# A change to a kernel

A Trainium2 kernel in raw Bass. Each change is traced through the code before it is run; then its result is given, and at the end why.

## The inputs

The reference program's inputs, by name, type and shape:

~~~text
x: float32 [50000, 160]
src: int32 [50000]
dst: int32 [50000]
edge_attr_10: float32 [50000, 10]
edge_attr_4: float32 [50000, 4]
edge_attr_8: float32 [50000, 8]
node_vec1: float32 [50000, 1]
L0_gnn_W1_s: float32 [64, 64]
L0_gnn_W1_v: float32 [32, 32]
L0_gnn_fc_w1: float32 [8, 64]
L0_gnn_fc_b1: float32 [64]
L0_gnn_fc_w2: float32 [64, 192]
L0_gnn_fc_b2: float32 [192]
L0_gnn_W2_s: float32 [96, 96]
L0_gnn_W2_v: float32 [96, 32]
L0_gnn_Wsc_s: float32 [64, 96]
L0_gnn_Wsc_v: float32 [32, 32]
L1_gnn_W_si0: float32 [64, 64]
L1_gnn_W_si1: float32 [32, 32]
L1_gnn_W_l1_0: float32 [64, 64]
L1_gnn_W_l1_1: float32 [32, 32]
L1_gnn_W_l2_00: float32 [64, 64]
L1_gnn_W_l2_10: float32 [32, 64]
L1_gnn_W_l2_01: float32 [64, 32]
L1_gnn_W_l2_11: float32 [32, 32]
L1_gnn_W_fc1: float32 [10, 100]
L1_gnn_W_fc2: float32 [100, 192]
~~~

## The kernel

This version passes the check below. Parts that the changes do not touch are left out, as marked.

~~~python
from contextlib import ExitStack
import numpy as np
import concourse.bass as bass
from concourse import mybir
F32 = mybir.dt.float32
I32 = mybir.dt.int32
BF16 = mybir.dt.bfloat16
ALU = mybir.AluOpType
ACT = mybir.ActivationFunctionType
AX = mybir.AxisListType
N = 50000
E = 50000
P = 128
MUL0, MUL1 = 64, 32
VEC = 3 * MUL1
D = MUL0 + VEC
SW = MUL0 + MUL1
# ... lines 18 to 20 left out
NT = 100
TILES = N // NT
PAIR = 2
NB = TILES // PAIR
RING = 8
ROW = 392
EP = P * ROW
CHUNKS = EP // P
REC = 6
LISTED = 512
TC = LISTED // P
EPS = 1e-5
PARTS = 3
HALF = P // PAIR
# ... lines 35 to 37 left out
HN = PARTS_X * NT
AHEAD, BEHIND = 3, 9
# ... lines 40 to 45 stand in the diff
    def __init__(self, n, m, uses, slot, half, tiles, serial):
        self.n, self.m, self.uses, self.slot, self.half, self.tiles, self.serial = n, m, uses, slot, half, tiles, serial
    def freed(self, depth):
        return self.n if self.serial else self.n - depth + 1
# ... lines 50 to 55 left out
def run_steps(step, count, begin=0):
# ... lines 57 to 65 left out
def hold(eng, sem, count):
    if isinstance(count, int) and count <= 0:
        return
    eng.wait_ge(sem, count)
def wait_apart(eng, sem, count, passed):
    if isinstance(count, int) and count <= 0:
        return
# ... lines 73 to 83 stand in the diff
            return ctx.enter_context(nc.sbuf_tensor(name, shape, dt))
        def ps(name, shape, dt=F32):
            return ctx.enter_context(nc.psum_tensor(name, shape, dt))
        def sem(name):
            return ctx.enter_context(nc.semaphore(name))
        ident = sb("ident", [P, P])
        iota_n = sb("iota_n", [P, PAIR, NT])
        neghalf = sb("neghalf", [P, 2 * PAIR])
# ... lines 92 to 97 stand in the diff
        win = sb("win", [P, S1, PAIR, REC], I32)
        starts = sb("starts", [TC, P], I32)
        tile_i = sb("tile_i", [P, TC], I32)
        bound = sb("bound", [P, 2 * TC])
        full = sb("full", [P, 2 * TC])
        low = sb("low", [P, 2 * TC])
        steps = sb("steps", [P, CHUNKS])
        ones = sb("ones", [P, P])
# ... lines 106 to 116 stand in the diff
        st = sb("st", [P, 2, 2, PAIR, 6])
        mv = sb("mv", [P, 2, 2, PAIR, 2])
# ... lines 119 to 128 left out
        ev = sb("ev", [P, S1, PAIR, 2, D])
# ... lines 130 to 135 left out
        pw = sb("pw", [P, PAIR, MUL0])
        qv = sb("qv", [P, PAIR, 3, MUL1])
        tv = sb("tv", [P, 2, PAIR, MUL1])
        msg = sb("msg", [P, 2, PAIR, 4, SW])
# ... lines 140 to 145 left out
        a_sb = sb("a_sb", [NT, TILES])
        long_a = sb("long_a", [NT, 1])
        hT_ps = ps("hT_ps", [P, PAIR, 512])
        xw_ps = ps("xw_ps", [P, PAIR, 512])
        agg_ps = ps("agg_ps", [P, PAIR, 512])
# ... lines 151 to 158 stand in the diff
    ident, iota_n, neghalf, zeros = v["ident"], v["iota_n"], v["neghalf"], v["zeros"]
    xn, xg, ee_sb, b2_parts, one_rows = v["xn"], v["xg"], v["ee_sb"], v["b2_parts"], v["one_rows"]
    dst_rows, dst_next, row_last = v["dst_rows"], v["dst_next"], v["row_last"]
    ee, ee_parts, fc1_parts = v["ee"], v["ee_parts"], v["fc1_parts"]
    long_tab, starts, agg_ps = v["long_tab"], v["starts"], v["agg_ps"]
    nf = ee[0].shape[0]
    e_buf = v["ev"][:, :, :, :, :].rearrange("p s j k c -> p (s j k c)")[:, 0:nf * ROW].rearrange("p (f r) -> p f r", r=ROW)
    e_parts = (v["hT"][:, :, :].rearrange("p s c -> p (s c)")[:, 0:PARTS * nf * ROW // 2].bitcast(BF16)
               .rearrange("p (g r) -> p g r", r=ROW))
    tile_i, bound, full, low, steps, ones, upper = (v[k] for k in ("tile_i", "bound", "full", "low", "steps", "ones", "upper"))
    iv = sb("iv", [P, 4 * P], I32)
    step_i = sb("step_i", [P, CHUNKS], I32)
    last_i = sb("last_i", [P, P], I32)
# ... lines 172 to 178 stand in the diff
    dflt = sb("dflt", [LISTED // 32, 32, 4], I32)
    w_parts = sb("w_parts", [nf + 1, PARTS, wts["fc1_0"].shape[1]], BF16)
# ... lines 181 to 191 stand in the diff
    s_w = sem("s_w")
    s_vec = v["s_vec"]
# ... lines 194 to 200 left out
    with nc.Block() as block:
        @block.sync
        def _(sp):
            sp.dma_start(last_i[:, :], row_last.partition_broadcast(P)).then_inc(s_last, 16)
            sp.dma_start(e_buf[:, :, :], ee[0].rearrange("f (p r) -> p f r", p=P)).then_inc(s_ee, 16)
            sp.dma_start(d_i[:, 0, :], dst_rows).then_inc(s_order, 16)
            sp.dma_start(d_i[:, 1, :], dst_next).then_inc(s_order, 16)
            for name in w:
                sp.dma_start(w[name][:, :], wts[name]).then_inc(s_w, 16)
            sp.dma_start(v["a_sb"][:, :], v["node_a"]).then_inc(s_w, 16)
            sp.wait_ge(s_iota, 5)
# ... lines 212 to 226 stand in the diff
                    hold(act, s_rest, 2 * (g - 1) + k + 1)
                    act.copy(e_parts[:, g * nf + k * nf // 2:g * nf + (k + 1) * nf // 2, :], e_buf[:, eh[k], :]).then_inc(s_cast, 1)
            act.wait_ge(s_wparts, 1)
            for g in range(PARTS):
                for i in range(PARTS):
                    at = (g * PARTS + i) * nf
                    act.dma_start(fc1_parts[at:at + nf, :], w_parts[0:nf, g, :]).then_inc(s_stack, 16)
                at = PARTS * PARTS * nf + g
                act.dma_start(fc1_parts[at:at + 1, :], w_parts[nf:nf + 1, g, :]).then_inc(s_stack, 16)
                for j in range(PAIR):
                    act.dma_start(b2_parts[j * HALF + g:j * HALF + g + 1, :], b_parts[:, g, :]).then_inc(s_stack, 16)
        @block.gpsimd
        def _(pool):
            pool.iota(tile_i[:, :], pattern=[[P, TC]], base=0, channel_multiplier=1).then_inc(s_iota, 1)
            pool.memset(one_rows[:, :], 1.0).then_inc(s_ones, 1)
# ... lines 242 to 257 left out
        def _(dve):
            def link(ins):
                count[0] += 1
                ins.then_inc(s_vec, 1)
                dve.wait_ge(s_vec, count[0])
# ... lines 263 to 300 left out
            ins.then_inc(s_wparts, 1)
# ... lines 302 to 304 left out
            for name, scale in (*((f"out{k}_0", agg0) for k in range(BLOCKS)), *((f"out{k}_1", agg1) for k in range(BLOCKS)),
                                ("fc1_1", 1 / np.sqrt(10.0))):
                dve.tensor_scalar(w[name][:, :], w[name][:, :], float(scale), None, ALU.mult)
            for name, scale in (("fc2_0", 1.0), ("fc2_1", np.sqrt(2.0) / np.sqrt(100.0))):
                ins = dve.tensor_scalar(w[name][:, :], w[name][:, :], float(scale), None, ALU.mult)
# ... lines 310 to 315 stand in the diff
                link(dve.tensor_scalar(scr[:, k % 2, :], found_i[:, k, :], bound[:, k:k + 1], 0.0, ALU.is_lt, ALU.add,
                                       accum_out=part[:, k:k + 1]))
            link(dve.scalar_tensor_tensor(out=low[:, :], in0=full[:, :], scalar=float(ROW), in1=part[:, :],
# ... lines 319 to 321 left out
            dve.tensor_scalar(low[:, :], low[:, :], ok[:, 0:1], None, ALU.mult).then_inc(s_to_pe, 1)
# ... lines 323 to 325 left out
        def _(pe):
            pe.wait_ge(s_to_pe, 1)
# ... lines 328 to 333 stand in the diff
        self.tile_i, self.bound, self.low, self.steps, self.ones, self.upper, self.ok = (
            v[k] for k in ("tile_i", "bound", "low", "steps", "ones", "upper", "ok"))
        self.scr = sb("scr_long", [P, CHUNKS])
        self.num = sb("num", [P, TC])
        self.chunks = sb("chunks", [P, TC])
        self.flag = sb("flag", [P, TC])
        self.pos = sb("pos", [P, TC])
        self.run = sb("run", [P, TC + 1])
        self.rec = sb("rec", [P, TC, 4])
        self.rec_i = sb("rec_i", [P, TC, 4], I32)
        self.pos_i = sb("pos_i", [P, TC], I32)
        self.tot_i = sb("tot_i", [P, 1], I32)
        self.s_list = v["s_list"]
        self.s_vec, self.links, self.s_to_pe, self.s_from_pe = v["s_vec"], v["links"], v["s_to_pe"], v["s_from_pe"]
        self.s_rec = sem("s_rec")
        self.s_scat = sem("s_scat")
        self.s_table = sem("s_table")
        self.table = v["ev"][P - 1:P].rearrange("p s j k c -> p (s j k c)")[:, 0:4 * LISTED + 1].bitcast(I32)
    def vector(self, dve):
        count = self.links
        def link(ins):
            count[0] += 1
            ins.then_inc(self.s_vec, 1)
            dve.wait_ge(self.s_vec, count[0])
        low, num, chunks, flag, pos, run, rec, bound, ok = self.low, self.num, self.chunks, self.flag, self.pos, self.run, self.rec, self.bound, self.ok
        link(dve.tensor_tensor(num[:, :], low[:, TC:2 * TC], low[:, 0:TC], ALU.subtract))
        for k in range(TC):
            link(dve.tensor_scalar(self.scr[:, :], self.steps[:, :], num[:, k:k + 1], 0.0, ALU.is_lt, ALU.add,
                                   accum_out=chunks[:, k:k + 1]))
        link(dve.tensor_scalar(chunks[:, :], chunks[:, :], -float(CHUNKS), ok[:, 0:1], ALU.add, ALU.mult))
        link(dve.tensor_scalar(chunks[:, :], chunks[:, :], float(CHUNKS), None, ALU.add))
        link(dve.tensor_scalar(flag[:, :], chunks[:, :], 1.5, None, ALU.is_gt))
        link(dve.tensor_scalar(pos[:, :], bound[:, 0:TC], float(N) - 0.5, None, ALU.is_lt))
        dve.tensor_tensor(flag[:, :], flag[:, :], pos[:, :], ALU.mult).then_inc(self.s_to_pe, 1)
        dve.wait_ge(self.s_from_pe, 3)
        link(dve.memset(run[:, 0:1], 0.0))
        for k in range(TC):
            link(dve.tensor_tensor(run[:, k + 1:k + 2], run[:, k:k + 1], self.agg_ps[:, 1, P + k:P + k + 1], ALU.add))
        link(dve.tensor_tensor(pos[:, :], run[:, 0:TC], self.agg_ps[:, 1, 0:TC], ALU.add))
        link(dve.tensor_scalar(pos[:, :], pos[:, :], -2.0 * LISTED, None, ALU.add))
        link(dve.tensor_tensor(pos[:, :], pos[:, :], flag[:, :], ALU.mult))
        link(dve.tensor_scalar(pos[:, :], pos[:, :], 2.0 * LISTED, None, ALU.add))
        dve.tensor_copy(self.pos_i[:, :], pos[:, :])
        link(dve.tensor_scalar(run[:, TC:TC + 1], run[:, TC:TC + 1], 1.0, None, ALU.max))
        dve.tensor_copy(self.tot_i[:, :], run[:, TC:TC + 1])
        dve.tensor_copy(rec[:, :, 0], self.tile_i[:, :])
        dve.tensor_copy(rec[:, :, 1], low[:, 0:TC])
        dve.tensor_copy(rec[:, :, 2], chunks[:, :])
        link(dve.tensor_copy(rec[:, :, 3], bound[:, 0:TC]))
        dve.tensor_copy(self.rec_i[:, :, :], rec[:, :, :]).then_inc(self.s_rec, 1)
# ... lines 384 to 387 left out
    def sync(self, sp):
        sp.wait_ge(self.s_rec, 1)
        sp.dma_start(self.long_num, self.tot_i[0:1, :]).then_inc(self.s_list, 16)
# ... lines 391 to 396 left out
    def copy_list(self, sp):
        sp.wait_ge(self.s_list, 32)
        sp.wait_ge(self.s_scat, 16 * TC)
        sp.dma_start(self.table[:, 0:4 * LISTED], self.long_tab.rearrange("a b -> (a b)").unsqueeze(0)).then_inc(self.s_table, 16)
        sp.dma_start(self.table[:, 4 * LISTED:4 * LISTED + 1], self.long_num).then_inc(self.s_table, 16)
    def count(self, eng):
        eng.wait_ge(self.s_table, 32)
# ... lines 404 to 406 left out
def one_layer(nc, ctx, layer, node_rows, edge_rows, new_dram, v):
    first = layer == 0
    w = {k[:-1]: t for k, t in v["w"].items() if k.endswith(str(layer))}
    ident, iota_n, neghalf, zeros = v["ident"], v["iota_n"], v["neghalf"], v["zeros"]
    win, starts, ee_sb, xg, xn, xo = v["win"], v["starts"], v["ee_sb"], v["xg"], v["xn"], v["xo"]
    st, mv, ve, rs, nmr, he, hn, she = v["st"], v["mv"], v["ve"], v["rs"], v["nmr"], v["he"], v["hn"], v["she"]
    hT, hid, xw_sb, pw, qv, tv, msg = v["hT"], v["hid"], v["xw_sb"], v["pw"], v["qv"], v["tv"], v["msg"]
# ... lines 414 to 420 stand in the diff
    if first:
        hid_ps = out_ps[:, 0, 2 * SW:2 * SW + P]
        w_ps = xw_ps[:, :, 0:xw]
    else:
        hid_ps = xw_ps[:, 1, 0:PAIR * P].rearrange("p (j e) -> p j e", j=PAIR)
        w_ps = xw_ps[:, 0, 0:PAIR * WN].rearrange("p (j c) -> p j c", j=PAIR)
# ... lines 427 to 437 stand in the diff
    long_tiles = v["long_tiles"]
    outw = SW if first else MUL0
    def sem(name):
        return ctx.enter_context(nc.semaphore(f"{name}{layer}"))
    def sem_first(name):
        return sem(name) if first else None
    win_in = v["win_sems"][layer]
    xn_in = [sem(f"xn_in{k}_") for k in range(S1)]
    xg_in = [sem(f"xg_in{k}_") for k in range(S1)]
    stored = [sem(f"stored{k}_") for k in range(S1)]
# ... lines 448 to 473 left out
    pw_ready = sem("pw_ready")
# ... lines 475 to 480 stand in the diff
    sel_ready = sem("sel_ready")
    agg_done = sem("agg_done")
# ... lines 483 to 487 left out
    rows_ready = sem("rows_ready")
# ... lines 489 to 494 left out
    def harmonics(t):
        return she[:, t.slot, 0:t.tiles, :] if first else win[:, t.slot, 0:t.tiles, 2:REC].bitcast(F32)
    def rows_of(dram, t):
        return dram[bass.ds(t.n * (PAIR * NT), PAIR * NT), :].rearrange("(j p) c -> p j c", p=NT)
    def in_parts(row):
        return row.rearrange("p (c m) -> p c m", c=PARTS_X)
    def wait_hT(eng, done, t, behind):
        eng.wait_ge(done, t.n + 1 if t.serial else min(t.n + behind + 1, NB))
    def second_pass(eng, n_long, load, chunk, finish):
        q = eng.alloc_register(f"chunks_before{layer}")
        eng.reg_mov(q, 0)
        with eng.Fori(0, n_long) as f:
            n_chunks = long_tiles.field(eng, f, 2, 1, CHUNKS)
            record = load(f)
# ... lines 509 to 512 left out
            done = eng.snap(q, min_val=1, max_val=TILES * CHUNKS)
            finish(Turn(done + (NB - 1), f + NB, done - 1, RING, 0, 1, True), record, f)
    def store_rows(eng, t):
# ... lines 516 to 531 stand in the diff
                if first:
                    hold(sp, she_ready, t.freed(RING))
# ... lines 534 to 539 stand in the diff
                if (u := T(LIST_AT)) and first and u.n == 0:
                    long_tiles.sync(sp)
                if (u := T(LIST_AT)) and first and u.n == LIST_AT:
                    long_tiles.copy_list(sp)
                if t:
# ... lines 545 to 550 left out
                        load_tile(t, j, first_edge[j])
                    if first:
# ... lines 553 to 562 stand in the diff
            n_long = run_steps(step, lambda: long_tiles.count(sp), -AHEAD if first else 0)
            edge = sp.alloc_register(f"edge{layer}")
            def load(f):
                tile = long_tiles.field(sp, f, 0, 0, TILES - 1)
                start = long_tiles.field(sp, f, 1, 0, EP - P)
                sp.reg_mov(edge, start)
# ... lines 569 to 576 stand in the diff
                sp.wait_ge(agg_done, t.n)
                load_waits(t)
                load_tile(t, 0, sp.snap(edge, min_val=0, max_val=EP - P))
                sp.reg_add(edge, edge, P)
                if first:
                    sp.dma_start(xn[0:NT, t.slot, 0, 0:D], node_rows[bass.ds(tile * NT, NT), :]).then_inc(xn_in[t.slot], 16)
            def finish(t, record, f):
                for k in range(RING):
                    sp.wait_ge(stored[k], per_store * len(range(k, NB, RING)))
                sp.wait_ge(ev_ready if first else rows_ready, t.m * PAIR + PAIR if first else t.m + 1)
# ... lines 587 to 604 stand in the diff
            def gather(t):
                wait_apart(pool, win_in[t.slot], (t.uses + 1) * (32 * t.tiles), passed)
                wait_apart(pool, he_ready if first else msg_ready, t.freed(RING), passed)
# ... lines 608 to 628 left out
            def step(T):
# ... lines 630 to 647 left out
        def _(dve):
# ... lines 649 to 664 left out
            def edge_h(t):
# ... lines 666 to 670 left out
                dve.tensor_tensor(he[:, t.half, :, 0:b, :], xg[:, t.slot, 0:b, :].rearrange(parts, c=PARTS_X), mean,
                                  ALU.subtract).then_inc(he_ready, 1)
            def residual(t):
# ... lines 674 to 677 left out
                parts = "p j (c m) -> p j c m"
                dve.tensor_tensor(xo[0:NT, t.slot, 0:b, :].rearrange(parts, c=PARTS_X), xn[0:NT, t.slot, 0:b, :].rearrange(parts, c=PARTS_X),
# ... lines 680 to 686 stand in the diff
                                  ALU.add).then_inc(base_added, 1)
            def scales(t):
# ... lines 689 to 691 left out
                dve.scalar_tensor_tensor(out=nmr[:, t.half, 0:b], in0=mv[:, t.half, 1, 0:b, 0], scalar=-1.0,
                                         in1=rs[:, t.half, 1, 0:b], op0=ALU.mult, op1=ALU.mult).then_inc(nmr_ready, 1)
                r = rs[:, t.half, 0, 0:b]
                hold(dve, scaled_ready, t.freed(RING))
                dve.tensor_tensor(she[:, t.slot, 0:b, :], win[:, t.slot, 0:b, 2:REC].bitcast(F32), r.unsqueeze(2).to_broadcast([P, b, 4]),
                                  ALU.mult).then_inc(she_ready, 1)
            def one_hot(t):
                b = t.tiles
                dve.wait_ge(win_in[t.slot], (t.uses + 1) * (32 * b))
                hold(dve, agg_done, t.freed(2))
                if t.serial:
                    dve.wait_ge(base_set, t.m - (NB - 1))
                    dve.tensor_copy(dst_f[:, :], win[:, t.slot, 0, 1:2]).then_inc(dst_ready, 1)
                    dve.wait_ge(dst_ready, t.uses + 1)
                    ins = dve.tensor_scalar(sel[:, t.half, 0, :], iota_n[:, 0, :], dst_f[:, 0:1], base[:, 0:1], ALU.subtract, ALU.is_equal)
                else:
                    rows = win[:, t.slot, 0:b, 1:2].to_broadcast([P, b, NT])
                    ins = dve.scalar_tensor_tensor(out=sel[:, t.half, 0:b, :], in0=iota_n[:, 0:b, :], scalar=float(t.n * PAIR * NT), in1=rows,
                                                   op0=ALU.add, op1=ALU.is_equal)
                ins.then_inc(sel_ready, 1)
            def operands(t):
# ... lines 713 to 717 left out
                e1 = harmonics(t)[:, :, 1:4].unsqueeze(3)
                return b, x_s, x_v, wt, e1
            def products(t):
                b, x_s, x_v, wt, e1 = operands(t)
                dve.wait_ge(xw_copied, t.n + 1)
                if first:
                    dve.wait_ge(she_ready, t.n + 1)
# ... lines 725 to 736 stand in the diff
                b, x_s, x_v, wt, e1 = operands(t)
                dve.wait_ge(scaled_ready, t.n + 1)
# ... lines 739 to 744 left out
                dve.tensor_tensor(msg[:, t.half, 0:b, 0, MUL0:SW], tv[:, 1, 0:b, :], wt[:, :, W_VV:W_SS],
                                  ALU.mult).then_inc(msg_ready, 1)
            def gated_vectors(t):
# ... lines 748 to 751 left out
                dve.tensor_tensor(g[:, :, SW:2 * SW].rearrange("p j (c m) -> p j c m", c=3),
                                  o[:, :, SW:2 * SW].rearrange("p j (c m) -> p j c m", c=3),
                                  g[:, :, 0:MUL1].unsqueeze(2).to_broadcast([NT, b, 3, MUL1]), ALU.mult).then_inc(gated_ready, 1)
            def new_rows(t):
                b = t.tiles
                if first:
# ... lines 758 to 760 left out
                    dve.tensor_tensor(xo[0:NT, t.slot, 0:b, 0:D], xo[0:NT, t.slot, 0:b, 0:D], g[:, :, MUL1:2 * SW],
                                      ALU.add).then_inc(rows_ready, 1)
                else:
                    dve.wait_ge(out_done, t.m + 1)
                    dve.wait_ge(base_added, t.m + 1)
                    for j in range(b):
                        ins = dve.scalar_tensor_tensor(out=xo[0:NT, t.slot, j, 0:D], in0=rows_ps[t.half][0:NT, j, :],
# ... lines 768 to 788 left out
            def step(T):
# ... lines 790 to 811 left out
                    one_hot(t)
                if (t := T(0)) and first:
# ... lines 814 to 819 stand in the diff
            def load(f):
                dve.wait_ge(base_in, f * 32 + 32)
                dve.tensor_scalar(base[:, 0:1], base_i[:, :], -1.0, None, ALU.mult).then_inc(base_set, 1)
# ... lines 823 to 846 left out
        def _(act):
# ... lines 848 to 855 left out
            def node_h(t):
# ... lines 857 to 859 left out
                for j in range(t.tiles):
                    ins = act.activation(hn[0:NT, t.half, :, j, :], in_parts(xn[0:NT, t.slot, j, :]), ACT.Relu, bias=nmr[0:NT, t.half, j:j + 1],
                                         scale=rs[0:NT, t.half, 1, j:j + 1])
                ins.then_inc(hn_ready, 1)
            def copy_hT(t):
# ... lines 865 to 869 left out
                act.copy(hT[:, t.slot, HE + NT:HE + HN], far_ps).then_inc(hT_copied, 1)
            def copy_xw(t):
# ... lines 872 to 874 left out
                if first:
                    act.copy(xw_sb[:, t.half, 0:b, 0:D + W_SS], xw_ps[:, 0:b, 0:D + W_SS]).then_inc(xw_copied, 1)
                    act.wait_ge(she_ready, t.n + 1)
                else:
                    act.copy(xw_sb[:, t.half, 0:b, D:D + W_SS], w_ps[:, 0:b, 0:W_SS]).then_inc(xw_copied, 1)
                    act.wait_ge(win_in[t.slot], (t.uses + 1) * (32 * b))
                for j in range(b):
# ... lines 882 to 887 stand in the diff
                    act.wait_ge(agg_closed, t.m - (NB - 1))
                else:
                    act.wait_ge(agg_done, t.n + 1)
# ... lines 891 to 893 left out
            def gates(t):
                if not first:
                    return
                b = t.tiles
                act.wait_ge(out_done, t.m + 1)
# ... lines 899 to 907 stand in the diff
                for j in range(t.tiles):
                    ins = act.activation(h2[:, :, j, :], in_parts(xo[0:NT, t.slot, j, :]), ACT.Relu, bias=nmr2[:, t.half, j:j + 1],
                                         scale=rs2[:, t.half, j:j + 1])
                ins.then_inc(h2_ready, 1)
            def copy_hT2(t):
# ... lines 913 to 916 left out
                act.copy(hT2[:, :], hT2_ps).then_inc(hT2_copied, 1)
            def scale_pre(t):
                act.wait_ge(pre_done, t.m + 1)
                for j in reversed(range(t.tiles)):
# ... lines 921 to 932 stand in the diff
                    node_h(t)
# ... lines 934 to 938 left out
                    copy_xw(t)
                if t := T(1):
# ... lines 941 to 948 stand in the diff
                if first:
# ... lines 950 to 955 stand in the diff
                if first:
# ... lines 957 to 962 left out
        def _(pe):
# ... lines 964 to 980 left out
            def radial(t):
                pe.wait_ge(win_in[t.slot], (t.uses + 1) * (32 * t.tiles))
                hold(pe, hid_ready, t.freed(1))
                if first:
# ... lines 985 to 993 stand in the diff
                    pe.wait_ge(hT_copied, t.n + 1)
# ... lines 995 to 1011 left out
                ins.then_inc(xw_done, 1)
# ... lines 1013 to 1018 stand in the diff
                for j in range(t.tiles):
# ... lines 1020 to 1022 left out
                ins.then_inc(agg_done, 1)
            def outputs(t):
                pe.wait_ge(aggT_copied, t.m + 1)
                hold(pe, rows_ready, t.freed_m(deep))
                if first:
                    pe.wait_ge(hid_ready, t.n + 1 if t.serial else min(t.n + BESIDE, NB))
                rows = rows_ps[0 if first else t.half]
# ... lines 1030 to 1061 left out
            def step(T):
# ... lines 1063 to 1096 left out
def kernel(**inputs):
# ... lines 1098 to 1101 left out
    def rows(v):
        return v.reshape(-1, MUL1, 3).transpose(0, 2, 1).reshape(-1, VEC)
# ... lines 1104 to 1109 left out
    edge_rec = np.zeros((EP, REC), np.int32)
# ... lines 1111 to 1120 left out
    for layer, name in enumerate(("edge_attr_8", "edge_attr_10")):
# ... lines 1122 to 1127 left out
        return np.concatenate([t, t], axis=0)
    def out_blocks(layer, scalars, vectors):
# ... lines 1130 to 1132 left out
        for c in range(3):
            t[(c + 1) * SW:(c + 2) * SW, outw + c * MUL1:outw + (c + 1) * MUL1] = vectors
        return {f"out{k}_{layer}": t[k * P:(k + 1) * P, c0:c1] for k, (c0, c1) in enumerate(out_cols(outw))}
# ... lines 1136 to 1145 stand in the diff
        return np.concatenate([m[:, MUL0:SW], m[:, :MUL0]], axis=1)
    g0 = {k[7:]: v for k, v in a.items() if k.startswith("L0_gnn_")}
    g1 = {k[7:]: v for k, v in a.items() if k.startswith("L1_gnn_")}
    weights = {
        "fc1_0": beside(np.concatenate([g0["fc_w1"], g0["fc_b1"][None]], axis=0)),
        "fc2_0": by_use(np.concatenate([g0["fc_w2"], g0["fc_w2"]], axis=0)), "b2_0": by_use(g0["fc_b2"][None]),
# ... lines 1152 to 1158 stand in the diff
    }
    arrays.update(weights)
# ... lines 1161 to 1172 left out
~~~

## The check

Each version is built for the chip and then run in the instruction-level simulator with its race detector on. The run must end, and the outputs must be finite and agree with the reference within bounds. A version can fail by a data race, a semaphore race, a deadlock, NaN or inf, wrong values, a read of memory that it has not written, or a refusal by the build. The simulator fills memory that was never written with NaN and refuses most reads of bytes that still belong to an earlier tile.

## Change 1, to the kernel above

~~~diff
--- before.py
+++ after.py
@@ -40,6 +40,8 @@
 PRE = 8
 BESIDE = 4
 LIST_AT = 40
+FEATS = 2
+STAGES = 4
 COUNT_AT = 3 * LIST_AT
 LAST = 6
 class Turn:
@@ -73,11 +75,11 @@
     eng.wait_ge(sem, count)
     eng.sem_inc(passed, 1)
 def build(nc, x, node_a, node_col, edge_rec, dst_rows, dst_next, row_last, ee, wts, out):
-    xmid = nc.dram_tensor("xmid", [N, D], F32, kind="Internal").ap()
-    sources = nc.dram_tensor("sources", [2, N, D], F32, kind="Internal").ap()
+    middle = nc.dram_tensor("middle", [N, 2, D], F32, kind="Internal").ap()
+    sources = nc.dram_tensor("sources", [N, D], F32, kind="Internal").ap()
     long_tab = nc.dram_tensor("long_tab", [LISTED, 4], I32, kind="Internal").ap()
     nf = ee[0].shape[0]
-    ee_parts = nc.dram_tensor("ee_parts", [PARTS * nf, EP], BF16, kind="Internal").ap()
+    ee_parts = [nc.dram_tensor(f"ee_parts{k}", [PARTS * e.shape[0], EP], BF16, kind="Internal").ap() for k, e in enumerate(ee)]
     long_num = nc.dram_tensor("long_num", [1, 1], I32, kind="Internal").ap()
     with ExitStack() as ctx:
         def sb(name, shape, dt=F32):
@@ -92,6 +94,9 @@
         zeros = sb("zeros", [P, 4 * P])
         w = {name: sb("w_" + name, list(ap.shape)) for name, ap in wts.items()}
         fc1_parts = sb("fc1_parts", [PARTS * PARTS * nf + PARTS, wts["fc1_0"].shape[1]], BF16)
+        nf1 = ee[1].shape[0]
+        fc1_parts1 = sb("fc1_parts1", [PARTS * PARTS * nf1, wts["fc1_1"].shape[1]], BF16)
+        w_parts1 = sb("w_parts1", [nf1, PARTS, wts["fc1_1"].shape[1]], BF16)
         one_rows = sb("one_rows", [P, P], BF16)
         b2_parts = sb("b2_parts", [P, WN], BF16)
         S1 = RING + 1
@@ -106,11 +111,13 @@
         upper = sb("upper", [P, P])
         ok = sb("ok", [P, 1])
         s_list = sem("s_list")
+        s_ee, s_cast, s_rest, s_parts, s_wparts = (sem(n) for n in ("s_ee", "s_cast", "s_rest", "s_parts", "s_wparts"))
+        found_i = sb("found_i", [P, 2 * TC, ROW], I32)
         s_vec = sem("s_vec")
         s_to_pe = sem("s_to_pe")
         s_from_pe = sem("s_from_pe")
         links = [0]
-        ee_sb = sb("ee_sb", [SW, S1, PAIR, 2 * P], BF16)
+        ee_sb = sb("ee_sb", [SW, S1, PAIR, P], BF16)
         xg = sb("xg", [P, S1, PAIR, XW])
         xn = sb("xn", [P, S1, PAIR, XW])
         xo = sb("xo", [P, S1, PAIR, XW])
@@ -151,8 +158,9 @@
         out_ps = ps("out_ps", [P, PAIR, 512])
         setup(nc, ctx, sb, sem, dict(locals()))
         long_tiles = LongTiles(nc, sb, sem, dict(locals()))
+        second_features = SecondFeatures(nc, sb, sem, dict(locals()))
         win_sems = [[sem(f"win_in{k}_{layer}") for k in range(S1)] for layer in range(2)]
-        for layer, (node_rows, edge_rows, new_dram) in enumerate([(x, x, xmid), (xmid, sources[0], out)]):
+        for layer, (node_rows, edge_rows, new_dram) in enumerate([(x, x, middle[:, 0, :]), (middle, sources, out)]):
             one_layer(nc, ctx, layer, node_rows, edge_rows, new_dram, dict(locals()))
 def setup(nc, ctx, sb, sem, v):
     w, wts = v["w"], v["wts"]
@@ -172,7 +180,7 @@
     d_i = sb("d_i", [P, 2, ROW], I32)
     scr = sb("scr", [P, 2, ROW])
     full_i = sb("full_i", [P, 2 * TC], I32)
-    found_i = sb("found_i", [P, 2 * TC, ROW], I32)
+    found_i = v["found_i"]
     part = sb("part", [P, 2 * TC])
     bad = sb("bad", [P, 1])
     ok = v["ok"]
@@ -181,11 +189,11 @@
     b_parts = sb("b_parts", [1, PARTS, WN], BF16)
     s_last = sem("s_last")
     s_order = sem("s_order")
-    s_ee = sem("s_ee")
-    s_cast = sem("s_cast")
-    s_rest = sem("s_rest")
-    s_parts = sem("s_parts")
-    s_wparts = sem("s_wparts")
+    s_ee = v["s_ee"]
+    s_cast = v["s_cast"]
+    s_rest = v["s_rest"]
+    s_parts = v["s_parts"]
+    s_wparts = v["s_wparts"]
     s_stack = sem("s_stack")
     s_iota = sem("s_iota")
     s_ones = sem("s_ones")
@@ -212,15 +220,15 @@
             sp.dma_start(long_tab.rearrange("(a b) c -> a b c", b=32), dflt[:, :, :]).then_inc(s_list, 16)
             for g in range(PARTS):
                 sp.wait_ge(s_cast, 2 * (g + 1))
-                sp.dma_start(ee_parts[g * nf:(g + 1) * nf, :].rearrange("f (p r) -> p f r", p=P), e_parts[:, g * nf:(g + 1) * nf, :]).then_inc(s_parts, 16)
+                sp.dma_start(ee_parts[0][g * nf:(g + 1) * nf, :].rearrange("f (p r) -> p f r", p=P), e_parts[:, g * nf:(g + 1) * nf, :]).then_inc(s_parts, 16)
             sp.wait_ge(s_list, 16)
             sp.wait_ge(s_parts, 16 * PARTS)
             sp.wait_ge(s_stack, 16 * (PARTS * PARTS + PARTS + PARTS * PAIR))
         @block.scalar
         def _(act):
             act.wait_ge(s_ones, 1)
-            act.copy(ee_sb[:, :, :, :].rearrange("p s j (h e) -> p (s j h) e", h=2),
-                     one_rows[0:SW, :].unsqueeze(1).to_broadcast([SW, 2 * PAIR * (RING + 1), P]))
+            act.copy(ee_sb[:, :, :, :].rearrange("p s j e -> p (s j) e"),
+                     one_rows[0:SW, :].unsqueeze(1).to_broadcast([SW, PAIR * (RING + 1), P]))
             act.wait_ge(s_ee, 16)
             for g in range(PARTS):
                 for k in range(2):
@@ -310,6 +318,12 @@
             link(ins)
             for name in ("fc2_0", "fc2_1"):
                 dve.tensor_scalar(w[name][:, W_VV:W_SS], w[name][:, W_VV:W_SS], float(r3), None, ALU.mult)
+            for g in range(PARTS):
+                ins = dve.tensor_copy(v["w_parts1"][:, g, :], w["fc1_1"][:, :])
+                if g < PARTS - 1:
+                    link(ins)
+                    link(dve.tensor_tensor(w["fc1_1"][:, :], w["fc1_1"][:, :], v["w_parts1"][:, g, :], ALU.subtract))
+            ins.then_inc(s_wparts, 1)
             remainder(1)
             for k in range(2 * TC):
                 dve.wait_ge(s_found[k // TC], 16 * TC)
@@ -328,6 +342,60 @@
             pe.matmul(agg_ps[:, 0, 0:1], ones[:, :], bad[:, :], start=True, stop=True).then_inc(s_from_pe, 1)
             pe.wait_ge(s_to_pe, 2)
             pe.transpose(agg_ps[0:TC, 1, 0:P], low[:, 0:TC], ident[:, :]).then_inc(s_from_pe, 1)
+class SecondFeatures:
+    def __init__(self, nc, sb, sem, v):
+        self.ee, self.parts_out, self.fc1, self.w_parts = v["ee"][1], v["ee_parts"][1], v["fc1_parts1"], v["w_parts1"]
+        self.nf = self.ee.shape[0]
+        self.e = v["found_i"][:, :, :].bitcast(F32).rearrange("p (b f) r -> p b f r", f=FEATS)
+        self.part = sb("part1", [P, STAGES, PARTS, FEATS, ROW], BF16)
+        self.s_ee, self.s_cast, self.s_rest, self.s_parts, self.s_wparts = (v[k] for k in ("s_ee", "s_cast", "s_rest", "s_parts", "s_wparts"))
+        self.cast0, self.rest0, self.parts0 = 2 * PARTS, 2 * (PARTS - 1), 16 * PARTS
+        self.n = self.nf // FEATS
+    def rows(self, c):
+        return slice(c * FEATS, (c + 1) * FEATS)
+    def casts(self, c, g):
+        return self.cast0 + sum(min(max(c + g - q, 0), self.n) for q in range(PARTS)) + sum(1 for q in range(g + 1) if 0 <= c + g - q < self.n)
+    def rests(self, c, g):
+        return self.rest0 + sum(min(max(c + g - q, 0), self.n) for q in range(PARTS - 1)) + sum(1 for q in range(g + 1) if 0 <= c + g - q < self.n)
+    def sync(self, sp, step):
+        if 0 <= step < self.n:
+            c = step
+            sp.wait_ge(self.s_ee, 16 * (c + 1))
+            if c >= STAGES:
+                sp.wait_ge(self.s_cast, self.casts(c - STAGES, PARTS - 1))
+            sp.dma_start(self.e[:, c % STAGES, :, :], self.ee[self.rows(c), :].rearrange("f (p r) -> p f r", p=P)).then_inc(self.s_ee, 16)
+        if 0 <= step - STAGES < self.n:
+            c = step - STAGES
+            sp.wait_ge(self.s_cast, self.casts(c, PARTS - 1))
+            for g in range(PARTS):
+                to = self.parts_out[g * self.nf + c * FEATS:g * self.nf + (c + 1) * FEATS, :].rearrange("f (p r) -> p f r", p=P)
+                sp.dma_start(to, self.part[:, c % STAGES, g, :, :]).then_inc(self.s_parts, 16)
+        if step == STAGES + self.n:
+            sp.wait_ge(self.s_wparts, 2)
+            for g in range(PARTS):
+                for i in range(PARTS):
+                    at = (g * PARTS + i) * self.nf
+                    sp.dma_start(self.fc1[at:at + self.nf, :], self.w_parts[:, g, :]).then_inc(self.s_parts, 16)
+    def scalar(self, act, step):
+        for g in range(PARTS):
+            c = step - 1 - g
+            if 0 <= c < self.n:
+                if g == 0:
+                    act.wait_ge(self.s_ee, 16 * (c + 2))
+                    if c >= STAGES:
+                        act.wait_ge(self.s_parts, self.parts0 + 16 * PARTS * (c - STAGES + 1))
+                else:
+                    act.wait_ge(self.s_rest, self.rests(c, g - 1))
+                act.copy(self.part[:, c % STAGES, g, :, :], self.e[:, c % STAGES, :, :]).then_inc(self.s_cast, 1)
+    def vector(self, dve, step):
+        for g in range(PARTS - 1):
+            c = step - 1 - g
+            if 0 <= c < self.n:
+                dve.wait_ge(self.s_cast, self.casts(c, g))
+                e = self.e[:, c % STAGES, :, :]
+                dve.tensor_tensor(e, e, self.part[:, c % STAGES, g, :, :], ALU.subtract).then_inc(self.s_rest, 1)
+    def stored(self, sp):
+        sp.wait_ge(self.s_parts, self.parts0 + 16 * PARTS * (self.n + PARTS))
 class LongTiles:
     def __init__(self, nc, sb, sem, v):
         self.agg_ps, self.long_tab, self.long_num = v["agg_ps"], v["long_tab"], v["long_num"]
@@ -414,7 +482,7 @@
     base, base_i, sel, aggT, fe = v["base"], v["base_i"], v["sel"], v["aggT"], v["fe"]
     st2, mv2, ve2, rs2, nmr2, h2, hT2, ev = (v[k] for k in ("st2", "mv2", "ve2", "rs2", "nmr2", "h2", "hT2", "ev"))
     hT_ps, xw_ps, agg_ps, out_ps = v["hT_ps"], v["xw_ps"], v["agg_ps"], v["out_ps"]
-    sources, a_sb, long_a, node_col = v["sources"], v["a_sb"], v["long_a"], v["node_col"]
+    made, a_sb, long_a, node_col = (v["sources"], v["middle"][:, 1, :]), v["a_sb"], v["long_a"], v["node_col"]
     xw = D + WN
     pre_ps = hT_ps[:, :, 0:2 * D].rearrange("p j (k c) -> p j k c", k=2)
     near_ps, far_ps, hT2_ps = hT_ps[:, 0, 0:HE + NT], hT_ps[:, 1, 0:2 * NT], hT_ps[:, 1, 2 * NT:2 * NT + HN]
@@ -427,11 +495,11 @@
     sums_ps = [agg_ps, agg_ps if first else hT_ps]
     rows_ps = [out_ps] if first else [out_ps[:, h, 0:PAIR * D].rearrange("p (j c) -> p j c", j=PAIR) for h in range(2)]
     deep = 1 if first else 2
-    edge_rec, long_tab, long_num, ee = v["edge_rec"], v["long_tab"], v["long_num"], v["ee_parts"] if layer == 0 else v["ee"][1]
+    edge_rec, long_tab, long_num, ee = v["edge_rec"], v["long_tab"], v["long_num"], v["ee_parts"][layer]
     nrow = ee.shape[0]
-    krad = PARTS * nrow + PARTS if first else SW
-    ee_all = ee_sb[:, :, :, 0:P] if first else ee_sb[:, :, :, :].bitcast(F32)
-    fc1 = v["fc1_parts"] if first else w["fc1_"]
+    krad = PARTS * nrow + PARTS if first else PARTS * nrow
+    fc1 = v["fc1_parts" if first else "fc1_parts1"]
+    second_features = v["second_features"]
     hidden = 64 if first else 100
     one_rows, b2_parts = v["one_rows"], v["b2_parts"]
     S1 = RING + 1
@@ -475,6 +543,7 @@
     qv_ready = sem("qv_ready")
     tv_ready = sem("tv_ready")
     msg_ready = sem("msg_ready")
+    spread_ready = None if first else sem("spread_ready")
     base_set = sem("base_set")
     dst_ready = sem("dst_ready")
     dst_f = v["dst_f"]
@@ -516,16 +585,14 @@
         eng.wait_ge(ev_ready, t.m * PAIR + PAIR)
         eng.dma_start(rows_of(new_dram, t), xo[0:NT, t.slot, :, 0:D]).then_inc(stored[t.slot], 16)
         for k in range(2):
-            eng.dma_start(rows_of(sources[k], t), ev[0:NT, t.slot, :, k, :]).then_inc(stored[t.slot], 16)
+            eng.dma_start(rows_of(made[k], t), ev[0:NT, t.slot, :, k, :]).then_inc(stored[t.slot], 16)
     with nc.Block() as block:
         @block.sync
         def _(sp):
             def load_tile(t, j, start):
                 sp.dma_start(win[:, t.slot, j, :], edge_rec[bass.ds(start, P), :]).then_inc(win_in[t.slot], 16)
-                rows = ee[:, bass.ds(start, P)]
-                if first:
-                    rows = rows.unsqueeze(0).to_broadcast([PARTS, nrow, P])
-                sp.dma_start(ee_all[0:PARTS * nrow if first else nrow, t.slot, j, :], rows).then_inc(win_in[t.slot], 16)
+                rows = ee[:, bass.ds(start, P)].unsqueeze(0).to_broadcast([PARTS, nrow, P])
+                sp.dma_start(ee_sb[0:PARTS * nrow, t.slot, j, :], rows).then_inc(win_in[t.slot], 16)
             cols = new_dram.shape[1]
             def load_waits(t):
                 hold(sp, sel_ready, t.freed(RING))
@@ -534,6 +601,7 @@
                     hold(sp, xo_ready, t.freed(RING))
                 else:
                     hold(sp, msg_ready, t.freed(RING))
+                    hold(sp, spread_ready, t.freed(RING))
                 hold(sp, hid_done, t.freed(RING))
             def step(T):
                 t = T(-AHEAD)
@@ -553,10 +621,15 @@
                         sp.dma_start(xn[0:NT, t.slot, :, 0:D], rows_of(node_rows, t)).then_inc(xn_in[t.slot], 16)
                 if (t := T(0)) and not first:
                     hold(sp, base_added, t.freed_m(RING))
-                    sp.dma_start(ev[0:NT, t.slot, :, 0, :], rows_of(node_rows, t)).then_inc(xn_in[t.slot], 16)
-                    sp.dma_start(ev[0:NT, t.slot, :, 1, :], rows_of(sources[1], t)).then_inc(xn_in[t.slot], 16)
+                    both = node_rows[bass.ds(t.n * (PAIR * NT), PAIR * NT), :, :].rearrange("(j p) k c -> p j k c", p=NT)
+                    sp.dma_start(ev[0:NT, t.slot, :, :, :], both).then_inc(xn_in[t.slot], 16)
                 if (t := T(PRE + 1)) and first and t.n < NB - LAST:
                     store_rows(sp, t)
+                if (t := T(7)) and not first:
+                    sp.wait_ge(rows_ready, t.m + 1)
+                    sp.dma_start(rows_of(new_dram, t), xo[0:NT, t.slot, :, 0:D]).then_inc(stored[t.slot], 16)
+                if first and T(0):
+                    second_features.sync(sp, T(0).n)
             regs = [sp.alloc_register(f"first_edge{layer}_{k}") for k in range(RING * PAIR)]
             if not first:
                 sp.load(regs, starts[0:1, 0:RING * PAIR])
@@ -569,8 +642,7 @@
                 sp.dma_start(base_i[:, :], long_tab[bass.ds(f, 1), 3:4].partition_broadcast(P)).then_inc(base_in, 16)
                 sp.dma_start(long_a[:, :], node_col[bass.ds(tile * NT, NT), :]).then_inc(base_in, 16)
                 if not first:
-                    sp.dma_start(ev[0:NT, RING, 0, 0, :], node_rows[bass.ds(tile * NT, NT), :]).then_inc(xn_in[RING], 16)
-                    sp.dma_start(ev[0:NT, RING, 0, 1, :], sources[1, bass.ds(tile * NT, NT), :]).then_inc(xn_in[RING], 16)
+                    sp.dma_start(ev[0:NT, RING, 0, :, :], node_rows[bass.ds(tile * NT, NT), :, :]).then_inc(xn_in[RING], 16)
                 return tile, start
             def chunk(t, record, j):
                 tile, start = record
@@ -587,18 +659,21 @@
                 sp.dma_start(new_dram[bass.ds(record[0] * NT, NT), :], xo[0:NT, t.slot, 0, 0:cols]).then_inc(stored[RING], 16)
                 if first:
                     for k in range(2):
-                        sp.dma_start(sources[k, bass.ds(record[0] * NT, NT), :], ev[0:NT, t.slot, 0, k, :]).then_inc(stored[RING], 16)
+                        sp.dma_start(made[k][bass.ds(record[0] * NT, NT), :], ev[0:NT, t.slot, 0, k, :]).then_inc(stored[RING], 16)
                 wait_apart(sp, stored[RING], f * per_store + per_store, passed)
             if first:
                 sp.load(regs, starts[0:1, 0:RING * PAIR])
                 sp.wait_ge(sel_ready, NB)
                 sp.wait_ge(she_ready, NB)
                 sp.wait_ge(hid_done, NB)
+                second_features.stored(sp)
+                second = v["ee_parts"][1]
                 for n in range(AHEAD):
                     for j in range(PAIR):
                         begin = sp.snap(regs[n * PAIR + j], min_val=0, max_val=EP - P)
                         sp.dma_start(win[:, n, j, :], edge_rec[bass.ds(begin, P), :]).then_inc(v["win_sems"][1][n], 16)
-                        sp.dma_start(ee_sb[:, :, :, :].bitcast(F32)[0:v["ee"][1].shape[0], n, j, :], v["ee"][1][:, bass.ds(begin, P)]).then_inc(v["win_sems"][1][n], 16)
+                        nrow1 = second.shape[0]
+                        sp.dma_start(ee_sb[0:PARTS * nrow1, n, j, :], second[:, bass.ds(begin, P)].unsqueeze(0).to_broadcast([PARTS, nrow1, P])).then_inc(v["win_sems"][1][n], 16)
             second_pass(sp, n_long, load, chunk, finish)
         @block.gpsimd
         def _(pool):
@@ -680,7 +755,7 @@
                                   hn[0:NT, t.half, :, 0:b, :].rearrange("p c j m -> p j c m"), ALU.add).then_inc(xo_ready, 1)
             def add_base(t):
                 b = t.tiles
-                dve.wait_ge(xn_in[t.slot], (t.m - (NB - 1)) * 32 if t.serial else (t.uses + 1) * 32)
+                dve.wait_ge(xn_in[t.slot], (t.m - (NB - 1)) * 16 if t.serial else (t.uses + 1) * 16)
                 if not t.serial:
                     hold(dve, stored[t.slot], t.uses * per_store)
                 dve.tensor_tensor(xo[0:NT, t.slot, 0:b, 0:D], ev[0:NT, t.slot, 0:b, 0, :], ev[0:NT, t.slot, 0:b, 1, :],
@@ -725,12 +800,15 @@
                 else:
                     dve.wait_ge(xg_in[t.slot], (t.uses + 1) * (16 * b))
                     dve.wait_ge(win_in[t.slot], (t.uses + 1) * (32 * b))
+                if not first:
+                    hold(dve, spread_ready, t.freed(1))
                 dve.tensor_tensor(pw[:, 0:b, :], x_s, wt[:, :, W_SV:W_VV], ALU.mult).then_inc(pw_ready, 1)
                 dve.tensor_tensor(qv[:, 0:b, :, :], x_v, e1.to_broadcast([P, b, 3, MUL1]), ALU.mult).then_inc(qv_ready, 1)
                 hold(dve, agg_done, t.freed(2))
-                dve.wait_ge(pw_ready, t.n + 1)
-                dve.tensor_tensor(msg[:, t.half, 0:b, 1:4, 0:MUL0], pw[:, 0:b, :].unsqueeze(2).to_broadcast([P, b, 3, MUL0]),
-                                  e1.to_broadcast([P, b, 3, MUL0]), ALU.mult)
+                if first:
+                    dve.wait_ge(pw_ready, t.n + 1)
+                    dve.tensor_tensor(msg[:, t.half, 0:b, 1:4, 0:MUL0], pw[:, 0:b, :].unsqueeze(2).to_broadcast([P, b, 3, MUL0]),
+                                      e1.to_broadcast([P, b, 3, MUL0]), ALU.mult)
                 dve.wait_ge(qv_ready, t.n + 1)
                 dve.tensor_tensor(tv[:, 0, 0:b, :], qv[:, 0:b, 0, :], qv[:, 0:b, 1, :], ALU.add).then_inc(tv_ready, 1)
             def messages(t):
@@ -814,6 +892,8 @@
                     edge_h(t)
                 if (t := T(5)) and not first:
                     add_base(t)
+                if (t := T(0)) and first:
+                    second_features.vector(dve, t.n)
             if first:
                 long_tiles.vector(dve)
             n_long = run_steps(step, lambda: long_tiles.count(dve))
@@ -882,6 +962,13 @@
                     ins = act.activation(xw_sb[:, t.half, j, D + W_SS:D + WN], w_ps[:, j, xw - SW:xw] if first else w_ps[:, j, W_SS:WN],
                                          ACT.Copy, scale=harmonics(t)[:, j, 0:1])
                 ins.then_inc(scaled_ready, 1)
+            def spread(t, j):
+                act.wait_ge(pw_ready, t.n + 1)
+                hold(act, agg_done, t.freed(2))
+                for c in range(3):
+                    ins = act.activation(msg[:, t.half, j, 1 + c, 0:MUL0], pw[:, j, :], ACT.Copy, scale=harmonics(t)[:, j, 1 + c:2 + c])
+                if j == t.tiles - 1:
+                    ins.then_inc(spread_ready, 1)
             def copy_agg(t):
                 b = t.tiles
                 if t.serial:
@@ -899,9 +986,6 @@
                 hold(act, rows_ready, t.freed_m(2))
                 act.activation(fe[0:NT, t.half, 0:b, 0:SW], out_ps[0:NT, 0:b, 0:SW],
                                ACT.Silu).then_inc(gates_ready, 1)
-            def store(t):
-                act.wait_ge(rows_ready, t.m + 1)
-                act.dma_start(rows_of(new_dram, t), xo[0:NT, t.slot, :, 0:D]).then_inc(stored[t.slot], 16)
             def node_h2(t):
                 act.wait_ge(nmr2_ready, t.m + 1)
                 hold(act, hT2_done, t.freed_m(1))
@@ -921,12 +1005,18 @@
                     act.activation(ev[0:NT, t.slot, j, :, :], pre_ps[0:NT, j, :, :], ACT.Copy,
                                    scale=node_attr(t, j)).then_inc(ev_ready, PAIR // t.tiles)
             def step(T):
+                if (t := T(0)) and first:
+                    second_features.scalar(act, t.n)
                 if (t := T(PRE)) and first:
                     copy_hT2(t)
                 if (t := T(2)) and first:
                     copy_hT(t)
+                if (t := T(3)) and not first:
+                    spread(t, 0)
                 if t := T(4):
                     copy_agg(t)
+                if (t := T(3)) and not first:
+                    spread(t, 1)
                 if (t := T(7)) and first:
                     node_h2(t)
                 if (t := T(1)) and first:
@@ -941,8 +1031,6 @@
                     hidden_act(t)
                 if (t := T(PRE)) and first and t.n >= NB - LAST:
                     store_rows(act, t)
-                if (t := T(6)) and not first:
-                    store(t)
             n_long = run_steps(step, lambda: long_tiles.count(act))
             def chunk(t, record, j):
                 hidden_act(t)
@@ -950,6 +1038,8 @@
                     node_h(t)
                     copy_hT(t)
                 copy_xw(t)
+                if not first:
+                    spread(t, 0)
             def finish(t, record, f):
                 copy_agg(t)
                 gates(t)
@@ -985,9 +1075,9 @@
                     hold(pe, gated_ready, t.m if t.serial else t.n - BESIDE + 1)
                 for j in range(t.tiles):
                     if first:
-                        ins = pe.matmul(hid_ps, fc1[:, j * HALF:j * HALF + P], ee_all[0:krad, t.slot, j, :], start=j == 0, stop=j == t.tiles - 1)
+                        ins = pe.matmul(hid_ps, fc1[:, j * HALF:j * HALF + P], ee_sb[0:krad, t.slot, j, :], start=j == 0, stop=j == t.tiles - 1)
                     else:
-                        ins = pe.matmul(hid_ps[0:fc1.shape[1], j, :], fc1[:, :], ee_all[0:krad, t.slot, j, :], start=True, stop=True)
+                        ins = pe.matmul(hid_ps[0:fc1.shape[1], j, :], fc1[:, :], ee_sb[0:krad, t.slot, j, :], start=True, stop=True)
                 ins.then_inc(hid_done, 1)
             def edges(t):
                 if first:
@@ -1013,6 +1103,8 @@
             def sums(t):
                 flat = msg[:, :, :, :, :].rearrange("p h j c m -> p h j (c m)")
                 pe.wait_ge(msg_ready, t.n + 1)
+                if not first:
+                    pe.wait_ge(spread_ready, t.n + 1)
                 pe.wait_ge(sel_ready, t.n + 1)
                 if not t.serial:
                     hold(pe, aggT_copied, t.freed_m(deep))
@@ -1136,10 +1228,6 @@
     def by_use(m):
         ss, sv, vs, vv = np.split(m, np.cumsum([MUL0, MUL0, MUL1]), axis=1)
         return np.concatenate([sv, vv, ss, vs], axis=1)
-    def below(m):
-        t = np.zeros((SW, m.shape[1]), np.float32)
-        t[:m.shape[0]] = m
-        return t
     def beside(m):
         return np.concatenate([m, np.zeros_like(m), m], axis=1)
     def gates_first(m):
@@ -1152,7 +1240,7 @@
         "lin0": halves([g0["W1_s"]], [g0["W1_v"]]),
         "sc0": halves([gates_first(g0["Wsc_s"])], [g0["Wsc_v"]]),
         **out_blocks(0, gates_first(g0["W2_s"]), g0["W2_v"]),
-        "fc1_1": below(g1["W_fc1"]), "fc2_1": by_use(g1["W_fc2"]),
+        "fc1_1": g1["W_fc1"], "fc2_1": by_use(g1["W_fc2"]),
         "pre": halves([g1["W_l1_0"], g1["W_si0"]], [g1["W_l1_1"], g1["W_si1"]]),
         **out_blocks(1, np.concatenate([g1["W_l2_00"], g1["W_l2_10"]], axis=0),
                      np.concatenate([g1["W_l2_01"], g1["W_l2_11"]], axis=0)),
~~~

### Trace

1. Hunks in order.
- Constants FEATS=2 and STAGES=4. `middle` [N,2,D], `sources` [N,D], and a list `ee_parts`.
- New SBUF `fc1_parts1` and `w_parts1`. `found_i` and five semaphores move up to `build`. `ee_sb` halves to P columns.
- Setup: `ee_parts[0]`, a reshaped fill of ones, and DVE work building `w_parts1` with an added `s_wparts` increment.
- New class `SecondFeatures`: buffer `part1`, with `s_ee`, `s_cast`, `s_rest`, `s_parts`.
- Layer code: `made`, `krad`, one `load_tile` form, `spread_ready`, one base load (16 instead of 32), the store moved from ACT at T(6) to SP at T(7), the `spread` function, calls to `second_features`, and PE waiting on `spread_ready`.
- Host: `below` removed.

2. `w_parts1`. `fc1_1` is scaled in the loop before the `fc2` loop, and `link(ins)` waits for the last of those instructions. Each subtract is linked after its copy, and the third copy carries `ins.then_inc(s_wparts, 1)`. SP waits `s_wparts` 2, while ACT in setup waits 1; the DVE increments come in order, so 1 means the first-layer parts. Closed.

3. Shapes. The removed `below` padded `fc1_1` to SW rows. The scale `1 / np.sqrt(10.0)` and the name `edge_attr_10` point to 10 features, so `nf1`=10, `ee_parts[1]` has 30 rows, and `nrow`=30. `PARTS * nrow` is 90, at most the 96 rows of `ee_sb`, and `fc1_parts1` has 9·10=90 rows, equal to `krad`. Operands are bf16 against bf16. Each row of `fc1_parts1` comes from nine DMAs, and `stored` waits for all of them. The shapes agree.

4. `e` view. `found_i` is [P,8,392] and splits into b=4, f=2. With `n`=5, features load into slots 0,1,2,3,0. Setup's readers of `found_i` are in an earlier block. No clash appears there.

5. Counts of `s_cast`. Setup gives 6. At ACT step s the casts are (s-1,0), (s-2,1), (s-3,2). `casts(0,2)`: the earlier-step sum is min(2,5)+1+0=3, the in-step sum is 3, so 12. By hand: step 1 has one, step 2 two, step 3 three; 6+6=12. The same engine issues all of them, so the threshold names the right cast. `rests(0,0)`=4+0+1=5, the first DVE subtract. Good.

6. Counts of `s_ee`. Setup gives 16; the load of c makes 16(c+2). Before each load SP runs `sp.wait_ge(self.s_ee, 16 * (c + 1))`, so only one load is in flight and ACT's threshold can only be met by its own load. Closed by that wait.

7. Counts of `s_parts`. Setup ends at 48. The store of c, at SP step c+4, issues three DMAs, each `.then_inc(self.s_parts, 16)`. ACT reuses `part1` slot 0 for c=4, g=0 at its step 5, after `act.wait_ge(self.s_parts, 48 + 48)` = 96. Question: can only the three stores of c=0 bring 96?

8. SP step 4: it loads c=4, waits `casts(0,2)`=12, then issues stores of c=0. SP step 5: c=5 is not below 5, so no load and no `s_ee` wait. It waits `casts(1,2)`: sums 3+2+1=6 before and 3 in step, so 15, then issues three stores of c=1 on the same `s_parts`. Cast (1,2) belongs to ACT step 4, before ACT reaches the wait for 96. Nothing SP executes in between waits on `s_parts`: the early holds of step 5 have n−8+1 ≤ 1 or concern other semaphores, and the store at `T(PRE + 1)` is not due.

9. So six DMAs may be in flight on one counter, each adding 16 in pieces as its engines finish. The Trainium skill's DMA page states that completion is not FIFO per issuing engine, and that two DMAs in flight on one semaphore can let a wait for the first one's total pass early. The threshold 96 can be filled by part of c=0's increments and part of c=1's. Same SP queue does not order them.

10. Consequence: ACT then writes `part1` slot 0 with cast (4,0), which a c=0 store may still be reading. That is a data race behind the ambiguous wait. In contrast, the total wait in `stored` is sound: 48+48·8=432, with 15 stores and 9 weight copies giving 48+384, every increment of the semaphore.

11. `spread`. It writes `msg[:, half, j, 1:4, 0:64]` while DVE writes other ranges. ACT waits `pw_ready` n+1 and `agg_done` freed(2); DVE holds `spread_ready` freed(1) before rewriting `pw`; PE waits `spread_ready`; SP holds it before refilling `win`. The order on ACT is spread(t,0), copy_agg(t-1), spread(t,1). copy_agg needs `agg_done` for t-1, whose spread ended a step earlier, so no cycle. In the serial pass tiles=1, so j=0 carries the increment.

12. Base load: `middle` read in one DMA of 16, with `(t.uses + 1) * 16`; both layer-0 stores go to `middle` halves. The serial load also gives 16, matching `(t.m - (NB - 1)) * 16`. The store at SP T(7) waits `rows_ready` t.m+1, and the rows need base loads from SP T(0), seven steps earlier. No cycle.

13. Space: `part1` adds 4·3·2·392·2=18816 bytes per partition and `ee_sb` gives back 4608. The total cannot be formed from the printed lines.

14. Weighing: the counts and shapes hold, and `spread` is closed on every side. What stays open is ACT's wait at 96 on `s_parts`, which increments of two store groups can meet; the data race on `part1` follows only from it. The expected first failure is a semaphore race, resting on printed lines alone.

Verdict before the run: it fails with a semaphore race (chance of passing: 22 in 100).

### Result

The version failed with a semaphore race.

~~~text
SemaphoreRace: Activation (I-29104) waits for semaphore $104 s_parts >= 96, which can be met by SP (I-483) (incremented it to 64), SP (I-484) (incremented it to 80), SP (I-485) (incremented it to 96) and also by SP (I-513) (incremented it to 112), SP (I-514) (incremented it to 128), SP (I-515) (incremented it to 144): on hardware the wait may pass after either.
~~~

## Trying a fix

Steps 7 to 10 found this fault: I-29104 is the wait at 96; I-483 to I-485 store c=0, and I-513 to I-515 store c=1. SP must see 48 + 48·c on `s_parts` before it issues group c, as it already does for `s_ee`.

~~~diff
--- before.py
+++ after.py
@@ -368,4 +368,5 @@
             c = step - STAGES
             sp.wait_ge(self.s_cast, self.casts(c, PARTS - 1))
+            sp.wait_ge(self.s_parts, self.parts0 + 16 * PARTS * c)
             for g in range(PARTS):
                 to = self.parts_out[g * self.nf + c * FEATS:g * self.nf + (c + 1) * FEATS, :].rearrange("f (p r) -> p f r", p=P)
~~~

Every increment of group 1 now follows the three of group 0, so only they can bring 96. SP's new waits, 48 to 240, need only stores from earlier steps, so no cycle arises. The weight copies have no partial wait, and 432 remains the total. No memory is added. The remaining risk is a fault in layer 1 that the first one hid, in `spread`, the later store or left-out lines. Chance of passing: 72 in 100.

The patched version passed the check.

The run confirms that the added wait removes the race on `s_parts` and that no second fault shows in the check; the patched version was not run on a chip. The patch cures the fault. It gives up the overlap between successive store groups. With the five pairs the trace works out, ACT waits for 96 alone, so waiting before c=1 would do: c=0 starts after setup's 48, and the waits for c=2 to 4 are spare order.

## Why change 1 failed

The deciding rule is on the Trainium skill's DMA page: each SDMA engine posts its own +1, so a wait for an intermediate total is safe only if no later DMA's increment can fill it. Before the change `s_parts` had only setup's wait for its whole total, `16 * PARTS`. By that page a chip could be harmed: one engine may still be reading pair 0's bytes when ACT overwrites them. No chip run shows it (not run).

The trace in hindsight. The forecast was right. Steps 7 to 9 decided it, and they hold.

Step 3, "Each row of `fc1_parts1` comes from nine DMAs", is false: nine DMAs fill the buffer, each writing ten of the 90 rows, so each row comes from one. Step 12, "both layer-0 stores go to `middle` halves", holds for the two stores that the base load reads, but as a count of layer 0's stores it is one short: `store_rows` issues three, two into `middle` and, through `made[0]`, one into `sources`.

The counts 12, 15, 5, 96 and 432 recompute. The patched version differs from the failing one only by the added wait, so the doubts closed in steps 11 and 12 and the open space total of step 13 bring no failure in the check.

To carry over. When a change stores successive groups of DMAs on one counting semaphore and another engine waits for an intermediate total, check that the next group's increments are ordered after that wait, or after all the increments that it counts. An issuer that waits for that total before the next group gives the second order; a wait for the final total of all increments needs neither.
